# A change to a kernel

A Trainium2 kernel in raw Bass. Each change is traced through the code before it is run; then its result is given, and at the end why.

## The inputs

The reference program's inputs, by name, type and shape:

~~~text
L0_attn_x: float32 [2, 4096, 512]
L0_attn_time_maa_x: float32 [512]
L0_attn_time_maa: float32 [4, 1, 1, 512]
L0_attn_maa_w1: float32 [128, 512]
L0_attn_maa_w2: float32 [4, 32, 512]
L0_attn_decay_w1: float32 [64, 512]
L0_attn_decay_w2: float32 [64, 512]
L0_attn_aaa_w1: float32 [16, 512]
L0_attn_aaa_w2: float32 [16, 512]
L0_attn_kkk_w1: float32 [16, 512]
L0_attn_kkk_w2: float32 [16, 512]
L0_attn_gate_w1: float32 [128, 512]
L0_attn_gate_w2: float32 [128, 512]
L0_attn_ma_w1: float32 [16, 512]
L0_attn_ma_w2: float32 [16, 512]
L0_attn_mk_w1: float32 [16, 512]
L0_attn_mk_w2: float32 [16, 512]
L0_attn_time_decay: float32 [512]
L0_attn_time_faaaa: float32 [512]
L0_attn_time_aaaaa: float32 [512]
L0_attn_time_misc_a: float32 [512]
L0_attn_time_misc_k: float32 [512]
L0_attn_Wr: float32 [512, 512]
L0_attn_Wk: float32 [512, 512]
L0_attn_Wv: float32 [512, 512]
L0_attn_Wo: float32 [512, 512]
L0_attn_ln_w: float32 [512]
L0_attn_ln_b: float32 [512]
L0_ffn_weight_q: int8 [512, 512]
L0_ffn_weight_scale: float32 [512]
L0_ffn_bias: float32 [512]
~~~

## The kernel

This version passes the check below. Parts that the changes do not touch are left out, as marked.

~~~python
from contextlib import ExitStack
import concourse.bass as bass
from concourse import mybir
F32 = mybir.dt.float32
BF16 = mybir.dt.bfloat16
I32 = mybir.dt.int32
ALU = mybir.AluOpType
ACT = mybir.ActivationFunctionType
AX = mybir.AxisListType
P = 128
HS = 32
CHUNK = 32
# ... lines 13 to 24 left out
def count(i, per_tile, k):
    return i * per_tile + k
def rwkv_ffn_kernel(nc, a, out):
    B, T, C = a["x"].shape
    KB = C // P
    QH = P // HS
    NC = TB // CHUNK
    G = KB * B * NC
    GS = KB * B
    TOK = B * TB
    W = KB * TOK
    NT = T // TB
    assert TOK == P and W == 512 and C % P == 0
    with ExitStack() as ctx:
# ... lines 39 to 42 left out
        w_r, w_k, w_v, w_o = (sb(f"w_{n}", [P, KB, C]) for n in "rkvo")
        w_ffn_int = sb("w_ffn_int", [P, KB, C, 2], I32)
        w_ffn = sb("w_ffn", [P, KB, C], BF16)
        w_maa1 = sb("w_maa1", [P, KB, P])
        w_maa2 = sb("w_maa2", [P, 4, C])
        w_hwa = sb("w_hwa", [P, KB, P])
        w_hk = sb("w_hk", [P, KB, P])
        w_gate1 = sb("w_gate1", [P, KB, P])
        w2 = sb("w2", [P, 5, C])
        DEC, AAA, MA, KKK, MK = range(5)
        w_gate2 = sb("w_gate2", [P, C])
        maa_x, faaaa, ln_w, ln_b = (sb(n, [P, KB]) for n in ("maa_x", "faaaa", "ln_w", "ln_b"))
        maa = sb("maa", [P, 4, KB])
# ... lines 56 to 62 left out
        head_f = sb("head_f", [P, KB, P])
# ... lines 64 to 75 left out
        xT = sb("xT", [P, KB, B, TB + 1])
        xx = sb("xx", [P, KB, B, TB])
        mix = sb("mix", [P, KB, B, TB])
        lo = sb("lo", [P, TOK])
        XWA, XK, XV, XRG = range(4)
        xm = [sb(f"xm_{n}", [P, KB, B, TB]) for n in ("wa", "k", "v", "rg")]
        hid = [sb(f"hid_{n}", [P, TOK]) for n in ("wa", "k", "g")]
# ... lines 83 to 96 left out
        def in_spare(groups):
            lo_, hi_ = spare_used[0], spare_used[0] + groups * HS
            assert hi_ <= KB * C * 2
# ... lines 100 to 127 left out
        qT = sb("qT", [P, KB, TOK], BF16)
        x2b = sb("x2b", [P, C])
        o_sb = sb("o_sb", [P, C])
        banks = [ctx.enter_context(nc.psum_tensor(f"bank{n}", [P, 512], F32)) for n in range(8)]
        fb, ob, rb = banks[:3], banks[3], banks[4:]
        MIX_BANK = (2, 0, 2, 2)
# ... lines 134 to 137 left out
        (p_xT, p_lo, p_xm, p_hid, p_hg, p_z, p_a, p_ma, p_mk, p_k, p_kkk, p_ss, p_v, p_r) = (
            sem(f"p_{n}") for n in "xT lo xm hid hg z a ma mk k kkk ss v r".split())
        (v_st1, v_xn, v_xx, v_mix, v_xm, v_sigc, v_w, v_cum, v_kk, v_ss, v_kkn, v_a, v_b, v_k1,
# ... lines 141 to 143 left out
        (a_carry, a_xT, a_lo, a_hid, a_hg, a_z, a_sig, a_a, a_ma, a_mk, a_k, a_sq, a_lnsig, a_p, a_pinv,
         a_lnss, a_rn, a_ew, a_v, a_r) = (
            sem(f"a_{n}") for n in
            "carry xT lo hid hg z sig a ma mk k sq lnsig p pinv lnss rn ew v r".split())
        g_rs1, g_xm, g_k2, g_k3, g_k4, g_b0 = (sem(f"g_{n}") for n in "rs1 xm k2 k3 k4 b0".split())
        (p_sb, p_sk, p_p1, p_p2, p_p3, p_t3, p_et, p_t, p_rhs, p_u, p_s, p_g, p_rk) = (
# ... lines 150 to 155 left out
        g_bl, g_kl, g_qk, g_pt, g_et, g_t0, g_sold = (sem(f"g_{n}") for n in "bl kl qk pt et t0 sold".split())
# ... lines 157 to 167 left out
        ] + [
            (w_ffn_int[:].rearrange("p k n two -> p k (n two)"),
             a["weight_q"].bitcast(I32).rearrange("(k p) n -> p k n", p=P)),
            (w_gate2[:], a["gate_w2"]),
# ... lines 172 to 181 left out
        padded_loads = [
# ... lines 183 to 187 left out
            (w2[0:R1, DEC, :], a["decay_w2"]),
            (w2[LIN:LIN + R2, AAA, :], a["aaa_w2"]),
            (w2[LIN + R2:LIN + 2 * R2, MA, :], a["ma_w2"]),
            (w2[0:R2, KKK, :], a["kkk_w2"]),
            (w2[LIN:LIN + R2, MK, :], a["mk_w2"]),
            (w2[ONE_ROW:ONE_ROW + 1, DEC, :], a["time_decay"]),
            (w2[ONE_ROW:ONE_ROW + 1, AAA, :], a["time_aaaaa"]),
            (w2[ONE_ROW:ONE_ROW + 1, MA, :], a["time_misc_a"]),
            (w2[ONE_ROW:ONE_ROW + 1, MK, :], a["time_misc_k"]),
        ] + [(w_maa2[RG * g:RG * (g + 1), g, :], a["maa_w2"][g]) for g in range(4)]
# ... lines 198 to 208 left out
        def pairs(bank):
            return bank[:].rearrange("p (g j t) -> p g j t", j=2, t=CHUNK)
        def singles(bank, n=0):
            return bank[:, n * GH * HS:(n + 1) * GH * HS].rearrange("p (g t) -> p g t", t=HS)
# ... lines 213 to 215 left out
        def step_part(bank, part):
            return bank[:, 0:U_AT].rearrange("p (g j t) -> p g j t", j=3, t=CHUNK)[:, :, part, :]
        def solutions(bank):
            return bank[:, U_AT:].rearrange("p (g t) -> p g t", t=HS)
# ... lines 220 to 259 left out
        def _(pool):
# ... lines 261 to 265 left out
            pool.memset(w_maa2[:], 0.0).then_inc(zeroed, 1)
            pool.memset(w_hwa[:], 0.0).then_inc(zeroed, 1)
            pool.memset(w_hk[:], 0.0).then_inc(zeroed, 1)
            pool.memset(w2[:], 0.0).then_inc(zeroed, 1)
# ... lines 270 to 305 left out
            def mixed_inputs(i, first, last):
                for n in range(first, last + 1):
                    pool.wait_ge(v_xm, count(i, 4, n + 1))
                    add(xm[n][:], xm[n][:], xT[:, :, :, 1:]).then_inc(g_xm, 1)
            def key_gate(i):
# ... lines 311 to 313 left out
                pool.wait_ge(a_k, count(i, 1, 1))
# ... lines 315 to 337 left out
            def bonus(m):
                pool.wait_ge(v_q, count(m, 1, 1))
                mul(qk, aq[:, :, 1, :], kt[:]).then_inc(g_qk, 1)
# ... lines 341 to 356 left out
            def tile_step(i, mix=True, project=True, solve=True, finish=True):
# ... lines 358 to 363 left out
                if solve:
# ... lines 365 to 369 left out
                    bonus(m)
                if project:
                    key_gate(i)
                if finish:
# ... lines 374 to 376 left out
                if mix:
                    mixed_inputs(j, XWA, XK)
# ... lines 379 to 381 left out
                if finish:
                    norm2_rstd(n)
                if mix:
                    mixed_inputs(j, XV, XRG)
                if finish:
# ... lines 387 to 389 left out
            tile_step(-1, project=False, solve=False, finish=False)
            tile_step(0, solve=False, finish=False)
            tile_step(1, finish=False)
# ... lines 393 to 398 left out
        def _(act):
            def run(out_, in_, func, **kw):
                return nc.scalar.activation(out_, in_, func, **kw)
            def front_transposed(i):
# ... lines 403 to 407 left out
                run(xT[:, :, :, 1:], fb[0][:].rearrange("p (k b t) -> p k b t", k=KB, b=B),
                    ACT.Copy).then_inc(a_xT, 1)
            def low_rank(i):
                act.wait_ge(p_lo, count(i, 1, 1))
                run(lo[:], fb[1][:, 0:TOK], ACT.Tanh).then_inc(a_lo, 1)
            def hidden(i, n):
                act.wait_ge(p_hid, count(i, 2, n + 1))
                bank = fb[n]
                run(hid[n][0:LIN, :], bank[0:LIN, 0:TOK], ACT.Tanh)
                run(hid[n][LIN:, :], bank[LIN:, 0:TOK], ACT.Identity, bias=one_row[LIN:, :]).then_inc(a_hid, 1)
            def gate_hidden(i):
                act.wait_ge(p_hg, count(i, 1, 1))
                run(hid[2][:], fb[1][:, 0:TOK], ACT.Tanh).then_inc(a_hg, 1)
            def keys(i):
                act.wait_ge(p_k, count(i, 1, 1))
                act.wait_ge(g_k4, count(i, 1, 0))
                run(kraw[:], fb[0][:], ACT.Copy).then_inc(a_k, 1)
            def decay_gate(i):
                act.wait_ge(p_z, count(i, 1, 1))
                run(z[:], fb[2][:], ACT.Copy).then_inc(a_z, 1)
                run(sig[:], fb[2][:], ACT.Sigmoid).then_inc(a_sig, 1)
            def squares(i):
                act.wait_ge(v_kk, count(i, 1, 1))
                run(sq[:], kk[:], ACT.Square).then_inc(a_sq, 1)
            def a_gate(i):
                act.wait_ge(p_a, count(i, 1, 1))
                act.wait_ge(v_b, count(i, 1, 0))
                run(ga[:], fb[0][:], ACT.Sigmoid).then_inc(a_a, 1)
            def ma_gate(i):
                act.wait_ge(p_ma, count(i, 1, 1))
                run(gma[:], fb[1][:], ACT.Sigmoid).then_inc(a_ma, 1)
            def mk_gate(i):
                act.wait_ge(p_mk, count(i, 1, 1))
                run(gmk[:], fb[0][:], ACT.Sigmoid).then_inc(a_mk, 1)
# ... lines 442 to 457 left out
            def queries(i):
                act.wait_ge(p_r, count(i, 1, 1))
                act.wait_ge(v_q, count(i, 1, 0))
                run(r_raw, fb[1][:].rearrange("p (g t) -> p g t", t=CHUNK), ACT.Copy).then_inc(a_r, 1)
            def values(i):
                act.wait_ge(p_v, count(i, 1, 1))
                act.wait_ge(v_kept, count(i, 1, 0))
                run(val[:], fb[2][:], ACT.Copy).then_inc(a_v, 1)
# ... lines 466 to 468 left out
            def power1(m, h):
                act.wait_ge(p_p1, count(m, 2, h + 1))
                run(pw[:, half(h), 0, :], singles(rb[h]), ACT.Copy).then_inc(a_p1, 1)
# ... lines 472 to 475 left out
                act.wait_ge(p_u, count(m, STEPS, step(c, h)))
                run(u_sb[:, step_half(h)], solutions(step_bank(c, h)), ACT.Copy).then_inc(a_u, 1)
            def outputs(m, c, h):
                act.wait_ge(v_snew, count(m, STEPS, step(c, h)))
                act.wait_ge(p_yc, count(m, 1, 0))
                run(y_sb[:].rearrange("p (g c t) -> p g c t", c=NC, t=CHUNK)[:, step_half(h), c, :],
                    step_part(step_bank(c, h), OUT), ACT.Copy).then_inc(a_y, 1)
            def output_gate(m):
                act.wait_ge(p_g, count(m, 1, 1))
                act.wait_ge(v_yg, count(m, 1, 0))
                run(gate[:], fb[0][:], ACT.Copy).then_inc(a_g, 1)
            def centred(n):
                act.wait_ge(p_yc, count(n, 1, 1))
                run(ysq[:], ob[:], ACT.Square).then_inc(a_ysq, 1)
                run(yc[:], ob[:], ACT.Copy).then_inc(a_yc, 1)
            def log_variance(n):
                act.wait_ge(p_var, count(n, 1, 1))
                run(gn_rstd[:], ob[:], ACT.Ln, bias=gn_eps[:]).then_inc(a_lnv, 1)
            def inverse_deviation(n):
                act.wait_ge(a_lnv, count(n, 1, 1))
                run(gn_rstd[:], gn_rstd[:], ACT.Exp, scale=-0.5).then_inc(a_rstd, 1)
            def quantised(n):
                act.wait_ge(p_qT, count(n, 1, 1))
                run(qT[:], ob[:].bitcast(BF16)[:, 0:W].rearrange("p (k t) -> p k t", k=KB),
                    ACT.Copy).then_inc(a_qT, 1)
            def tile_step(i, mix=True, project=True, solve=True, finish=True):
                j, m, n = i + 1, i - 1, i - 2
                if finish:
# ... lines 504 to 527 stand in the diff
                if project:
                    logarithms(i)
                if solve:
                    power(m, 1, p_p3, a_p3)
                if finish:
                    inverse_deviation(n)
                if project:
                    queries(i)
                    exponentials(i)
                    key_decay(i)
                if solve:
                    cross(m, 0)
                    cross(m, 1)
                if project:
                    values(i)
                if mix:
                    front_transposed(j)
                    low_rank(j)
                if solve:
                    for h in range(2):
                        solution(m, 0, h)
                    output_gate(m)
                    for h in range(2):
                        outputs(m, 0, h)
                if project:
                    gate_hidden(i)
                if solve:
                    for h in range(2):
# ... lines 556 to 558 left out
                if mix:
                    for h in range(2):
                        hidden(j, h)
                if finish:
# ... lines 563 to 565 left out
            tile_step(-1, project=False, solve=False, finish=False)
            tile_step(0, solve=False, finish=False)
            tile_step(1, finish=False)
# ... lines 569 to 574 left out
        def _(dve):
# ... lines 576 to 588 left out
            def normalised(i):
                dve.wait_ge(g_rs1, count(i, 1, 1))
                dve.wait_ge(p_xT, count(i, 1, 0))
                V.tensor_scalar(xn[:], xin[:], mv1[:, 0:1], rs1[:, 1:2], ALU.subtract,
                                ALU.mult).then_inc(v_xn, 1)
            def shift_mix(i):
# ... lines 595 to 597 left out
                for k in range(KB):
# ... lines 599 to 601 left out
            def mixed_inputs(i, first, last):
                for n in range(first, last + 1):
                    dve.wait_ge(p_xm, count(i, 4, n + 1))
                    g = (1, 2, 3, 0)[n]
                    bank = fb[MIX_BANK[n]]
                    for k in range(KB):
                        ins = V.scalar_tensor_tensor(
                            xm[n][:, k], bank[:, k * TOK:(k + 1) * TOK].rearrange("p (b t) -> p b t", b=B),
                            maa[:, g, k:k + 1], xx[:, k], ALU.add, ALU.mult)
                    ins.then_inc(v_xm, 1)
            def removal_keys(i):
                dve.wait_ge(p_kkk, count(i, 1, 1))
                dve.wait_ge(a_k, count(i, 1, 1))
                tt(kk[:], fb[1][:], kraw[:], ALU.add).then_inc(v_kk, 1)
            def decay_sums(i):
                dve.wait_ge(a_sig, count(i, 1, 1))
                V.tensor_scalar(lnsig[:], sig[:], SIG_FLOOR, None, ALU.max).then_inc(v_sigc, 1)
                V.tensor_tensor_scan(cum[:], chunk_reset[:], sig[:], 0.0, ALU.mult, ALU.add).then_inc(v_cum, 1)
            def key_norm(i):
                dve.wait_ge(p_ss, count(i, 1, 1))
                V.tensor_scalar(rn[:], fb[2][:], KK_FLOOR, None, ALU.max).then_inc(v_ss, 1)
# ... lines 623 to 632 left out
            def removal_directions(i):
                dve.wait_ge(a_rn, count(i, 1, 1))
                dve.wait_ge(v_kk, count(i, 1, 1))
# ... lines 636 to 651 left out
            def token_major_values(m):
                dve.wait_ge(a_v, count(m, 1, 1))
# ... lines 654 to 660 left out
            def masked(out_, bank, mask):
                return tt(out_.rearrange("p g j t -> p g (j t)"),
                          bank[:].rearrange("p (g j) -> p g j", j=2 * CHUNK),
# ... lines 664 to 695 left out
            def bonus(m):
                dve.wait_ge(p_rk, count(m, 1, 1))
                dve.wait_ge(g_z3, count(m, 1, 0))
                tt(by_chunk(rkv), by_chunk(fb[1]), val_kept, ALU.mult).then_inc(v_rkv, 1)
            def head_norm(n):
# ... lines 701 to 703 left out
                for k in range(KB):
# ... lines 705 to 722 left out
                V.tensor_scalar(rs2[:, 0:1], mv2[:, 1:2], LN_EPS, None, ALU.add).then_inc(v_st2, 1)
            def quantise(n):
                dve.wait_ge(g_rs2, count(n, 1, 1))
                V.tensor_scalar(x2n[:], xres[:], mv2[:, 0:1], rs2[:, 1:2], ALU.subtract, ALU.mult).then_inc(v_x2n, 1)
                dve.wait_ge(v_x2n, count(n, 1, 1))
                V.tensor_reduce(qs[:, 0:1], x2n[:], AX.X, ALU.max, apply_absolute_value=True).then_inc(v_qs, 1)
                dve.wait_ge(v_qs, count(n, 3, 1))
                V.tensor_scalar(qs[:, 1:2], qs[:, 0:1], Q_EPS, 1.0 / 127.0, ALU.max, ALU.mult).then_inc(v_qs, 1)
                dve.wait_ge(v_qs, count(n, 3, 2))
                V.reciprocal(qs[:, 2:3], qs[:, 1:2]).then_inc(v_qs, 1)
                dve.wait_ge(v_qs, count(n, 3, 3))
                V.tensor_scalar(x2n[:], x2n[:], qs[:, 2:3], ROUND, ALU.mult, ALU.add).then_inc(v_q1, 1)
                dve.wait_ge(v_q1, count(n, 1, 1))
                V.tensor_scalar(q_bf[:], x2n[:], ROUND, 127.0, ALU.subtract, ALU.min).then_inc(v_q2, 1)
            def feed_forward(n):
                dve.wait_ge(p_ffn, count(n, 1, 1))
                V.scalar_tensor_tensor(o_sb[:], ob[:], qs[:, 1:2], ffn_scale[:], ALU.mult,
                                       ALU.mult).then_inc(v_ffn, 1)
            def tile_step(i, mix=True, project=True, solve=True, finish=True):
                j, m, n = i + 1, i - 1, i - 2
                if solve:
                    enter(m)
                    scores_b(m, 0)
                    token_major_values(m)
                    scores_b(m, 1)
                if mix:
                    norm_input(j)
                if solve:
# ... lines 751 to 765 stand in the diff
                    transpose_power(m, 0, a_p2, v_p2T)
                    add_power(m, 0, v_t1)
                if project:
                    key_norm(i)
                if solve:
                    transpose_power(m, 1, a_p2, v_p2T)
                    add_power(m, 1, v_t1)
                    transpose_power(m, 0, a_p3, v_p3T)
                    add_power(m, 0, v_t2)
                if project:
                    key_decay(i)
                if solve:
                    transpose_power(m, 1, a_p3, v_p3T)
                    add_power(m, 1, v_t2)
                    half_inverse(m, 0)
                if finish:
                    head_norm(n)
                if solve:
                    half_inverse(m, 1)
                if project:
                    removal_directions(i)
                if mix:
                    shift_mix(j)
                if solve:
                    inverse(m, 0)
                if finish:
                    gate_heads(n)
                if mix:
                    mixed_inputs(j, XWA, XWA)
                if solve:
                    inverse(m, 1)
                    right_hand_sides(m, 0, 0)
                    bonus(m)
                    right_hand_sides(m, 0, 1)
                if mix:
                    mixed_inputs(j, XK, XK)
                if solve:
                    update_state(m, 0, 0)
                if mix:
                    mixed_inputs(j, XV, XV)
                if finish:
# ... lines 807 to 811 left out
                if mix:
                    mixed_inputs(j, XRG, XRG)
                if finish:
# ... lines 815 to 817 left out
                if solve:
                    for h in range(2):
                        update_state(m, 1, h)
                if finish:
                    feed_forward(n)
            dve.wait_ge(loaded, ALL_LOADED)
            dve.wait_ge(const_done, 1)
            V.tensor_copy(w_ffn[:], w_ffn_int[:, :, :, 0])
            for k in range(KB):
                V.tensor_scalar(head_f[:, k, :], head_ones[:], faaaa[:, k:k + 1], None, ALU.mult)
            V.tensor_scalar(head_avg[:], head_ones[:], 1.0 / HS, None, ALU.mult).then_inc(dve_const, 1)
            dve.wait_ge(dve_const, 1)
            tt(head_center[:], ident[:], head_avg[:], ALU.subtract).then_inc(const_done, 1)
            tile_step(-1, project=False, solve=False, finish=False)
            tile_step(0, solve=False, finish=False)
            tile_step(1, finish=False)
            with dve.Fori(2, NT - 1) as i:
                tile_step(i)
            tile_step(NT - 1, mix=False)
            tile_step(NT, mix=False, project=False)
            tile_step(NT + 1, mix=False, project=False, solve=False)
        @block.tensor
        def _(pe):
            mm = nc.tensor.matmul
            def full(bank, weights, x, blocks, n=TOK):
                for o in blocks:
                    for k in range(KB):
# ... lines 845 to 852 stand in the diff
            def systems(groups):
                return [(n, g, quad(h)) for n, g in groups for h in range(QH)]
            def half_systems(h):
                return systems([(n, GH * h + n) for n in range(GH)])
            def part_systems(h, part):
                return half_systems(h)[part * GH * QH // 2:(part + 1) * GH * QH // 2]
            def step_systems(c, h):
                return systems([(j, (SH * h + j) * NC + c) for j in range(SH)])
            def hold():
                pe.sem_inc(pe_turns, 1)
            def transposed_input(i):
                pe.wait_ge(v_xn, count(i, 1, 1))
                pe.wait_ge(a_mk, count(i, 1, 0))
                for k in range(KB):
                    ins = nc.tensor.transpose(fb[0][:, k * TOK:(k + 1) * TOK], xn[:, k * P:(k + 1) * P], ident[:])
                ins.then_inc(p_xT, 1)
            def low_rank(i):
# ... lines 870 to 884 stand in the diff
                if n == 1:
                    pe.wait_ge(a_hg, count(i, 1, 0))
                full(fb[n], w, x, [0]).then_inc(p_hid, 1)
            def keys(i, blocks):
                if blocks[0] == 0:
                    pe.wait_ge(a_hid, count(i, 2, 1))
                    pe.wait_ge(g_xm, count(i, 4, XK + 1))
# ... lines 892 to 916 stand in the diff
                    pe.wait_ge(a_ma, count(i, 1, 1))
                ins = full(fb[1], w_r, xm[XRG], blocks)
                if blocks[-1] == KB - 1:
                    ins.then_inc(p_r, 1)
            def gate_hidden(i):
                pe.wait_ge(v_rkv, count(i, 1, 0))
                full(fb[1], w_gate1, xm[XRG], [0]).then_inc(p_hg, 1)
            def values(i, blocks):
                if blocks[0] == 0:
                    pe.wait_ge(g_xm, count(i, 4, XV + 1))
                    pe.wait_ge(v_ss, count(i, 1, 1))
# ... lines 928 to 943 stand in the diff
                             aq[q, g].rearrange("p j t -> p (j t)"), start=True, stop=True)
                return ins
            def scores_b(m, h, part):
                if h == 0 and part == 0:
                    pe.wait_ge(v_q, count(m, 1, 1))
                    pe.wait_ge(a_y, count(m, STEPS, 0))
                    hold()
                ins = scores(rb[h], h, part, bt)
                if part == 1:
                    ins.then_inc(p_sb, 1)
            def scores_k(m, h, part):
                if h == 0 and part == 0:
                    pe.wait_ge(v_k, count(m, 1, 1))
                    hold()
                ins = scores(rb[2 + h], h, part, kt)
                if part == 1:
                    ins.then_inc(p_sk, 1)
            def power1(m, h):
                pe.wait_ge(g_pt, count(m, 2, h + 1))
                pe.wait_ge(v_pm, count(m, 2, h + 1))
                hold()
                for n, g, q in half_systems(h):
                    ins = mm(rb[h][q, HS * n:HS * n + HS], pt[q, g, :], pm[q, g, 0, :], start=True, stop=True)
                ins.then_inc(p_p1, 1)
            def square_and_apply(m, h, part, transposed, inverse_so_far, done):
                if part == 0:
                    pe.wait_ge(transposed, count(m, 2, h + 1))
# ... lines 971 to 1001 left out
            def from_values(m, c, h):
                bank = step_bank(c, h)
# ... lines 1004 to 1009 left out
                for j, g, q in step_systems(c, h):
                    mm(bank[q, 3 * CHUNK * j:3 * CHUNK * (j + 1)], vT[q, g, :], km[q, g].rearrange("p j t -> p (j t)"),
                       start=(j == 0), stop=False, skip_group_check=True)
            def from_state(m, c, h):
                bank, old = step_bank(c, h), state[c % 2]
                pe.wait_ge(v_state, count(m, STEPS, step(c, h)))
                hold()
                for j, g, q in step_systems(c, h):
                    ins = mm(bank[q, 3 * CHUNK * j:3 * CHUNK * j + 2 * CHUNK], old[q, SH * h + j, :],
                             aq[q, g].rearrange("p j t -> p (j t)"), start=False, stop=False, skip_group_check=True)
                ins.then_inc(p_rhs, 1)
            def solve_step(m, c, h):
                bank = step_bank(c, h)
                pe.wait_ge(v_t, count(m, 2, h + 1))
                pe.wait_ge(v_rhs, count(m, STEPS, step(c, h)))
                hold()
                for j, g, q in step_systems(c, h):
                    ins = mm(bank[q, U_AT + HS * j:U_AT + HS * (j + 1)], pw[q, g, 1, :], rhs_sb[q, SH * h + j, :],
                             start=False, stop=True, skip_group_check=True)
                ins.then_inc(p_u, 1)
            def from_solutions(m, c, h):
                bank = step_bank(c, h)
                if c == 0 and h == 0:
                    pe.wait_ge(v_blT, count(m, 1, 1))
                pe.wait_ge(a_u, count(m, STEPS, step(c, h)))
                hold()
                for j, g, q in step_systems(c, h):
                    ins = mm(bank[q, 3 * CHUNK * j + CHUNK:3 * CHUNK * (j + 1)], u_sb[q, SH * h + j, :],
                             pm[q, g, 1:3].rearrange("p j t -> p (j t)"), start=False, stop=True,
                             skip_group_check=True)
                ins.then_inc(p_s, 1)
            def centre_heads(n):
                pe.wait_ge(a_y, count(n, STEPS, STEPS))
                pe.wait_ge(v_ffn, count(n, 1, 0))
                mm(ob[:], head_center[:], y_sb[:], start=True, stop=True).then_inc(p_yc, 1)
            def head_variance(n):
                pe.wait_ge(a_yc, count(n, 1, 1))
                mm(ob[:], head_avg[:], ysq[:], start=True, stop=True).then_inc(p_var, 1)
            def project_out(n, blocks):
                if blocks[0] == 0:
                    pe.wait_ge(v_yg, count(n, 1, 1))
                for k in blocks:
                    ins = mm(ob[:], yc[:, k * TOK:(k + 1) * TOK], w_o[:, k, :], start=(k == 0), stop=(k == KB - 1))
                if blocks[-1] == KB - 1:
                    ins.then_inc(p_o, 1)
            def quantised(n):
                pe.wait_ge(v_q2, count(n, 1, 1))
                for k in range(KB):
                    ins = nc.tensor.transpose(ob[:].bitcast(BF16)[:, k * TOK:(k + 1) * TOK],
                                              q_bf[:, k * P:(k + 1) * P], ident_bf[:])
                ins.then_inc(p_qT, 1)
            def feed_forward(n):
                pe.wait_ge(a_qT, count(n, 1, 1))
                for k in range(KB):
                    ins = mm(ob[:], qT[:, k, :], w_ffn[:, k, :], start=(k == 0), stop=(k == KB - 1))
# ... lines 1065 to 1216 stand in the diff
            tile_step(-1, project=False, solve=False, finish=False)
            tile_step(0, solve=False, finish=False)
            tile_step(1, finish=False)
            with pe.Fori(2, NT - 1) as i:
                tile_step(i)
            tile_step(NT - 1, mix=False)
            tile_step(NT, mix=False, project=False)
            tile_step(NT + 1, mix=False, project=False, solve=False)
def kernel(**inputs):
    import numpy as np
    import concourse.bacc as bacc
    from concourse.bass_utils import run_bass_kernel_spmd
    def turned(v):
        return np.ascontiguousarray(np.asarray(v).T)
    def by_channel(v):
        v = np.asarray(v)
        v = v.reshape(*v.shape[:-1], v.shape[-1] // P, P)
        return np.ascontiguousarray(np.moveaxis(v, -1, 0))
    given = {n.removeprefix("L0_attn_").removeprefix("L0_ffn_"): np.asarray(v) for n, v in inputs.items()}
    laid = {}
    for n, v in given.items():
        if n in ("maa_w1", "decay_w1", "aaa_w1", "kkk_w1", "gate_w1", "ma_w1", "mk_w1", "Wr", "Wk", "Wv", "Wo",
                 "weight_q"):
            v = turned(v)
        elif n == "time_maa":
            v = by_channel(v.reshape(4, -1))
        elif n in ("time_maa_x", "time_faaaa", "ln_w", "ln_b"):
            v = by_channel(v)
# ... lines 1245 to 1256 left out
~~~

## The check

Each version is built for the chip and then run in the instruction-level simulator with its race detector on. The run must end, and the outputs must be finite and agree with the reference within bounds. A version can fail by a data race, a semaphore race, a deadlock, NaN or inf, wrong values, a read of memory that it has not written, or a refusal by the build. The simulator fills memory that was never written with NaN and refuses most reads of bytes that still belong to an earlier tile.

## Change 1, to the kernel above

~~~diff
--- before.py
+++ after.py
@@ -504,24 +504,20 @@
                     centred(n)
                 if project:
                     keys(i)
-                if solve:
-                    power1(m, 0)
-                if project:
                     squares(i)
-                if solve:
-                    power1(m, 1)
-                if project:
                     decay_gate(i)
                     a_gate(i)
                 if solve:
+                    power1(m, 0)
+                if project:
+                    ma_gate(i)
+                if solve:
+                    power1(m, 1)
+                if project:
+                    mk_gate(i)
+                if solve:
                     power(m, 0, p_p2, a_p2)
-                if project:
-                    ma_gate(i)
-                if solve:
                     power(m, 1, p_p2, a_p2)
-                if project:
-                    mk_gate(i)
-                if solve:
                     power(m, 0, p_p3, a_p3)
                 if finish:
                     log_variance(n)
@@ -751,15 +747,16 @@
                     scores_k(m, 0)
                 if project:
                     removal_keys(i)
+                if mix:
+                    normalised(j)
                 if solve:
                     scores_k(m, 1)
+                if project:
+                    decay_sums(i)
+                if solve:
                     transpose_power(m, 0, a_p1, v_p1T)
-                if mix:
-                    normalised(j)
-                if solve:
                     transpose_power(m, 1, a_p1, v_p1T)
                 if project:
-                    decay_sums(i)
                     key_gate(i)
                 if solve:
                     token_major_keys(m)
@@ -845,8 +842,8 @@
                         ins = mm(bank[:, o * n:(o + 1) * n], weights[:, k, o * P:(o + 1) * P],
                                  x[:, k].rearrange("p b t -> p (b t)"), start=(k == 0), stop=(k == KB - 1))
                 return ins
-            def second(bank, weights, hidden):
-                for o in range(KB):
+            def second(bank, weights, hidden, blocks):
+                for o in blocks:
                     ins = mm(bank[:, o * TOK:(o + 1) * TOK], weights[:, o * P:(o + 1) * P], hidden[:],
                              start=True, stop=True)
                 return ins
@@ -870,15 +867,18 @@
                 pe.wait_ge(v_mix, count(i, 1, 1))
                 pe.wait_ge(a_r, count(i, 1, 0))
                 full(fb[1], w_maa1, mix, [0]).then_inc(p_lo, 1)
-            def mixed_input(i, n):
-                if n == XWA:
-                    pe.wait_ge(a_lo, count(i, 1, 1))
-                    pe.wait_ge(a_v, count(i, 1, 0))
-                if n == XV:
-                    pe.wait_ge(v_xm, count(i, 4, XWA + 1))
-                if n == XRG:
-                    pe.wait_ge(v_xm, count(i, 4, XV + 1))
-                second(fb[MIX_BANK[n]], w_maa2[:, (1, 2, 3, 0)[n], :], lo).then_inc(p_xm, 1)
+            def mixed_input(i, n, blocks):
+                if blocks[0] == 0:
+                    if n == XWA:
+                        pe.wait_ge(a_lo, count(i, 1, 1))
+                        pe.wait_ge(a_v, count(i, 1, 0))
+                    if n == XV:
+                        pe.wait_ge(v_xm, count(i, 4, XWA + 1))
+                    if n == XRG:
+                        pe.wait_ge(v_xm, count(i, 4, XV + 1))
+                ins = second(fb[MIX_BANK[n]], w_maa2[:, (1, 2, 3, 0)[n], :], lo, blocks)
+                if blocks[-1] == KB - 1:
+                    ins.then_inc(p_xm, 1)
             def hidden(i, n):
                 x, w = ((xm[XWA], w_hwa), (xm[XK], w_hk))[n]
                 pe.wait_ge(g_xm, count(i, 4, n + 1))
@@ -892,25 +892,40 @@
                 ins = full(fb[0], w_k, xm[XK], blocks)
                 if blocks[-1] == KB - 1:
                     ins.then_inc(p_k, 1)
-            def removal_keys(i):
-                pe.wait_ge(a_hid, count(i, 2, 2))
-                second(fb[1], w2[:, KKK, :], hid[1]).then_inc(p_kkk, 1)
-            def decay_gate(i):
-                pe.wait_ge(v_xm, count(i, 4, XRG + 1))
-                second(fb[2], w2[:, DEC, :], hid[0]).then_inc(p_z, 1)
-            def a_gate(i):
-                pe.wait_ge(a_k, count(i, 1, 1))
-                second(fb[0], w2[:, AAA, :], hid[0]).then_inc(p_a, 1)
-            def ma_gate(i):
-                pe.wait_ge(v_kk, count(i, 1, 1))
-                second(fb[1], w2[:, MA, :], hid[0]).then_inc(p_ma, 1)
+            def removal_keys(i, blocks):
+                if blocks[0] == 0:
+                    pe.wait_ge(a_hid, count(i, 2, 2))
+                ins = second(fb[1], w2[:, KKK, :], hid[1], blocks)
+                if blocks[-1] == KB - 1:
+                    ins.then_inc(p_kkk, 1)
+            def decay_gate(i, blocks):
+                if blocks[0] == 0:
+                    pe.wait_ge(v_xm, count(i, 4, XRG + 1))
+                ins = second(fb[2], w2[:, DEC, :], hid[0], blocks)
+                if blocks[-1] == KB - 1:
+                    ins.then_inc(p_z, 1)
+            def a_gate(i, blocks):
+                if blocks[0] == 0:
+                    pe.wait_ge(a_k, count(i, 1, 1))
+                ins = second(fb[0], w2[:, AAA, :], hid[0], blocks)
+                if blocks[-1] == KB - 1:
+                    ins.then_inc(p_a, 1)
+            def ma_gate(i, blocks):
+                if blocks[0] == 0:
+                    pe.wait_ge(v_kk, count(i, 1, 1))
+                ins = second(fb[1], w2[:, MA, :], hid[0], blocks)
+                if blocks[-1] == KB - 1:
+                    ins.then_inc(p_ma, 1)
             def key_norm(i):
                 pe.wait_ge(a_sq, count(i, 1, 1))
                 pe.wait_ge(a_sig, count(i, 1, 1))
                 mm(fb[2][:], head_ones[:], sq[:], start=True, stop=True).then_inc(p_ss, 1)
-            def mk_gate(i):
-                pe.wait_ge(a_a, count(i, 1, 1))
-                second(fb[0], w2[:, MK, :], hid[1]).then_inc(p_mk, 1)
+            def mk_gate(i, blocks):
+                if blocks[0] == 0:
+                    pe.wait_ge(a_a, count(i, 1, 1))
+                ins = second(fb[0], w2[:, MK, :], hid[1], blocks)
+                if blocks[-1] == KB - 1:
+                    ins.then_inc(p_mk, 1)
             def queries(i, blocks):
                 if blocks[0] == 0:
                     pe.wait_ge(g_xm, count(i, 4, XRG + 1))
@@ -928,16 +943,21 @@
                 ins = full(fb[2], w_v, xm[XV], blocks)
                 if blocks[-1] == KB - 1:
                     ins.then_inc(p_v, 1)
-            def bonus(m):
-                pe.wait_ge(g_qk, count(m, 1, 1))
-                for k in range(KB):
+            def bonus(m, blocks):
+                if blocks[0] == 0:
+                    pe.wait_ge(g_qk, count(m, 1, 1))
+                for k in blocks:
                     ins = mm(fb[1][:, k * TOK:(k + 1) * TOK], head_f[:, k, :],
                              qk[:, k * B * NC:(k + 1) * B * NC].rearrange("p g t -> p (g t)"),
                              start=True, stop=True)
-                ins.then_inc(p_rk, 1)
-            def output_gate(m):
-                pe.wait_ge(a_hg, count(m, 1, 1))
-                second(fb[0], w_gate2, hid[2]).then_inc(p_g, 1)
+                if blocks[-1] == KB - 1:
+                    ins.then_inc(p_rk, 1)
+            def output_gate(m, blocks):
+                if blocks[0] == 0:
+                    pe.wait_ge(a_hg, count(m, 1, 1))
+                ins = second(fb[0], w_gate2, hid[2], blocks)
+                if blocks[-1] == KB - 1:
+                    ins.then_inc(p_g, 1)
             def scores(bank, h, part, keys_):
                 for n, g, q in part_systems(h, part):
                     ins = mm(bank[q, 64 * n:64 * n + 64], keys_[q, g, :],
@@ -1065,152 +1085,163 @@
                 ins.then_inc(p_ffn, 1)
             def tile_step(i, mix=True, project=True, solve=True, finish=True):
                 j, m, n = i + 1, i - 1, i - 2
+                if project:
+                    keys(i, [0])
+                    keys(i, [1])
+                    keys(i, [2])
+                    keys(i, [3])
                 if solve:
                     scores_b(m, 0, 0)
-                if project:
-                    keys(i, [0])
+                if finish:
+                    centre_heads(n)
                 if solve:
                     scores_b(m, 0, 1)
-                if finish:
-                    centre_heads(n)
+                if project:
+                    removal_keys(i, [0, 1])
                 if solve:
                     scores_b(m, 1, 0)
+                if project:
+                    removal_keys(i, [2, 3])
+                if solve:
                     scores_b(m, 1, 1)
                 if project:
-                    keys(i, [1])
+                    decay_gate(i, [0, 1])
+                    decay_gate(i, [2, 3])
                 if solve:
                     scores_k(m, 0, 0)
-                if project:
-                    keys(i, [2])
-                if solve:
                     scores_k(m, 0, 1)
-                if project:
-                    keys(i, [3])
+                if finish:
+                    head_variance(n)
                 if solve:
                     scores_k(m, 1, 0)
                 if project:
-                    removal_keys(i)
+                    a_gate(i, [0, 1])
+                    a_gate(i, [2, 3])
                 if solve:
                     scores_k(m, 1, 1)
                 if project:
-                    decay_gate(i)
+                    ma_gate(i, [0, 1])
                 if solve:
                     power1(m, 0)
-                if finish:
-                    head_variance(n)
+                if project:
+                    ma_gate(i, [2, 3])
+                    key_norm(i)
                 if solve:
                     power1(m, 1)
                 if project:
-                    a_gate(i)
+                    mk_gate(i, [0, 1])
                 if solve:
                     power2(m, 0, 0)
                 if project:
-                    ma_gate(i)
+                    mk_gate(i, [2, 3])
                 if solve:
                     power2(m, 0, 1)
                 if project:
-                    key_norm(i)
+                    queries(i, [0])
                 if solve:
                     power2(m, 1, 0)
+                if project:
+                    queries(i, [1])
+                if solve:
                     power2(m, 1, 1)
-                if project:
-                    mk_gate(i)
-                if solve:
                     power3(m, 0, 0)
                 if project:
-                    queries(i, [0])
+                    queries(i, [2])
                 if solve:
                     power3(m, 0, 1)
                 if project:
-                    queries(i, [1])
+                    queries(i, [3])
                 if solve:
                     power3(m, 1, 0)
                 if project:
-                    queries(i, [2])
+                    values(i, [0])
                 if solve:
                     power3(m, 1, 1)
                     half_inverse(m, 0)
                 if project:
-                    queries(i, [3])
-                    values(i, [0])
+                    values(i, [1])
                 if solve:
                     half_inverse(m, 1)
                 if project:
-                    values(i, [1])
+                    values(i, [2])
                 if solve:
                     cross(m, 0)
                 if project:
-                    values(i, [2])
+                    values(i, [3])
                 if solve:
                     cross(m, 1)
-                if project:
-                    values(i, [3])
                 if mix:
                     transposed_input(j)
+                    low_rank(j)
                 if solve:
                     from_values(m, 0, 0)
                 if mix:
-                    low_rank(j)
+                    mixed_input(j, XWA, [0, 1])
                 if solve:
                     inverse(m, 0)
                 if mix:
-                    mixed_input(j, XWA)
+                    mixed_input(j, XWA, [2, 3])
+                    mixed_input(j, XK, [0, 1])
                 if solve:
                     from_values(m, 0, 1)
                 if mix:
-                    mixed_input(j, XK)
-                if solve:
+                    mixed_input(j, XK, [2, 3])
+                if solve:
+                    bonus(m, [0, 1])
                     inverse(m, 1)
-                    bonus(m)
+                    bonus(m, [2, 3])
+                if finish:
+                    project_out(n, [0])
+                if solve:
                     from_state(m, 0, 0)
-                if finish:
-                    project_out(n, [0])
-                if solve:
                     from_state(m, 0, 1)
                 if finish:
                     project_out(n, [1])
                 if solve:
                     from_values(m, 1, 0)
                 if mix:
-                    mixed_input(j, XV)
+                    mixed_input(j, XV, [0, 1])
+                    mixed_input(j, XV, [2, 3])
                 if solve:
                     solve_step(m, 0, 0)
+                    solve_step(m, 0, 1)
                 if finish:
                     project_out(n, [2])
                 if solve:
-                    solve_step(m, 0, 1)
                     from_values(m, 1, 1)
                 if finish:
                     project_out(n, [3])
+                if solve:
+                    from_solutions(m, 0, 0)
                 if mix:
                     pe.wait_ge(v_xm, count(j, 4, XK + 1))
                 if solve:
-                    from_solutions(m, 0, 0)
-                    output_gate(m)
+                    output_gate(m, [0, 1])
                     from_solutions(m, 0, 1)
+                    output_gate(m, [2, 3])
+                    from_state(m, 1, 0)
                 if project:
                     gate_hidden(i)
                 if solve:
-                    from_state(m, 1, 0)
-                if mix:
-                    mixed_input(j, XRG)
-                if solve:
                     from_state(m, 1, 1)
+                if mix:
+                    mixed_input(j, XRG, [0, 1])
+                if solve:
+                    solve_step(m, 1, 0)
+                if mix:
+                    mixed_input(j, XRG, [2, 3])
+                if solve:
                     pe.wait_ge(a_g, count(m, 1, 1))
-                    solve_step(m, 1, 0)
+                    solve_step(m, 1, 1)
                 if mix:
                     hidden(j, 0)
                 if solve:
-                    solve_step(m, 1, 1)
+                    from_solutions(m, 1, 0)
+                    from_solutions(m, 1, 1)
                 if mix:
                     hidden(j, 1)
-                if solve:
-                    from_solutions(m, 1, 0)
                 if finish:
                     quantised(n)
-                if solve:
-                    from_solutions(m, 1, 1)
-                if finish:
                     feed_forward(n)
             pe.wait_ge(loaded, ALL_LOADED)
             pe.wait_ge(const_done, 2)
~~~

### Trace

1. The hunks in order.
 - ACT `tile_step`: `power1`, `squares`, `decay_gate`, `a_gate`, `ma_gate`, `mk_gate` and `power(p2)` change order. Semaphores p_p1, v_kk, p_z, p_a, p_ma, p_mk, p_p2; buffers z, sig, ga, gma, gmk, pw.
 - DVE `tile_step`: `normalised(j)` and `decay_sums(i)` move earlier (xn, lnsig, cum).
 - PE `second` takes `blocks`.
 - PE `mixed_input`, `removal_keys`, `decay_gate`, `a_gate`, `ma_gate`, `mk_gate`, `bonus` and `output_gate` are split: waits on block 0, increment on block KB-1 (fb[0..2]).
 - PE `tile_step` is reordered.

2. Split counts. W = 512 and TOK = 128 give KB = 4, so `[0, 1]` holds the wait and `[2, 3]` the increment. Every pair in `tile_step` appears once, so each of p_kkk, p_z, p_a, p_ma, p_mk, p_rk and p_g rises by 1 per tile, and p_xm by 4, as `count(i, 4, n + 1)` expects. All callers of `second` pass blocks; `hidden` uses `full`.

3. Does splitting break accumulation? Each matmul in `second` and in `bonus` has `start=True, stop=True`. The Trainium skill's PSUM page says `first_mm` clears bits over the bank, not data, so finished columns survive. Between the halves only other banks are written: rb, or ob for `project_out`. No fb bank gets an open accumulation group between two halves.

4. fb[0] round one tile. `hidden(j,0)`, then `keys` behind `pe.wait_ge(a_hid, count(i, 2, 1))`; `a_gate` behind a_k; `mk_gate` behind a_a; `transposed_input` behind `a_mk, count(j,1,0)`, which is tile i; `mixed_input` XK follows the XWA wait on a_lo, which rests on v_mix and so on the copy out of fb[0]; `output_gate` behind `v_xm, count(j, 4, XK + 1)`. That wait now stands after `from_solutions(m,0,0)` but still before `output_gate`. The a_g wait moved behind `solve_step(m,1,0)`, yet stays ahead of `hidden(j, 0)`, the next fb[0] write.

5. fb[1] and fb[2]. `removal_keys` waits a_hid 2, `ma_gate` v_kk, `queries` a_ma, `low_rank` a_r, `bonus` comes after the a_lo wait, `gate_hidden` waits v_rkv, and `hidden(j,1)` waits a_hg. On fb[2]: `decay_gate` waits v_xm 4, `key_norm` a_sig (after the z copy on the same queue), `values` v_ss, XWA a_v, XV v_xm 1, XRG v_xm 3. Every wait is kept.

6. Without mix (i = NT-1), is `bonus(m, [0, 1])`, now ahead of `inverse(m, 1)`, still after ACT's read of fb[1] in `queries(i)`? `inverse(m, 0)` still precedes it, and ACT copies `cross` after `queries`. The waits inside `inverse` are left out, so that link cannot be quoted; `inverse` consuming the copied cross term is the natural reading.

7. Front-half cycle check, with i in the loop. PE starts with `keys` 0 to 3, whose a_hid and g_xm come from the previous step. ACT's `centred(n)` needs p_yc, and `centre_heads` follows `scores_b(m,0,0)`. ACT `keys` gives a_k. DVE needs p_sb, then p_sk of half 0, then p_kkk; PE issues these before `a_gate` and `ma_gate`. DVE then gives v_kk, which releases PE's `ma_gate` and ACT's `squares`. ACT's `decay_gate` and `a_gate` need p_z and p_a, both issued before `ma_gate`.

8. Next, PE `power1(m,0)` needs v_pm and g_pt, not any later ACT work in print. PE `key_norm` needs a_sq and a_sig; ACT runs both before `power1(m,0)`. ACT's `ma_gate` sits between the two power1 copies and PE finishes `ma_gate` before `power1(m,1)`. PE `mk_gate` needs a_a, which is ahead of power1 on ACT.

9. Can `mk_gate` halves trap ACT? `mk_gate(i, [2, 3])` follows `power2(m,0,0)`, which waits v_p1T of half 0. DVE's order is `removal_keys`, `normalised(j)`, `scores_k(m,1)`, `decay_sums(i)`, `transpose_power(m,0)`. The last needs a_p1 of half 0, which ACT gives before `mk_gate`; `decay_sums` needs a_sig, already given. ACT's p2 copies come after `mk_gate`, and PE's `power3(m,0,0)` after `power2(m,1,1)`. The chain advances.

10. New overwrites from earlier issue. ACT now writes z and sig after v_kk(i) rather than after power1. v_kk is raised after all of the previous step's DVE work on a FIFO queue, so DVE readers are finished. gma is guarded by `act.wait_ge(g_k4, count(i, 1, 0))` for the Pool side. lnsig and cum are written after a_sig(i), behind the previous tile's ACT work. xn keeps `p_xT, count(i, 1, 0)`.

11. Middle section. `low_rank(j)` now precedes `from_values(m,0,0)`. It needs v_mix; on DVE before `shift_mix` stand `half_inverse` and `removal_directions`, none fed by `from_values`. XWA's first half before `inverse(m,0)` needs a_lo and a_v only. DVE's `bonus` comes before `right_hand_sides(m,0,1)`, and PE issues both bonus halves before `from_state`.

12. Tail: is there a cycle at XRG? PE's p_xm for XRG now follows `solve_step(m,1,0)`, which waits v_rhs. Were DVE's `right_hand_sides(m,1,0)` after `mixed_inputs(j, XRG, XRG)`, the two would wait for ever. Its place lies in lines 807 to 811 or 815 to 817, left out. The second gap stands between a finish call and a separate `if solve:`, so a solve call ending there would have joined that block; the first gap fits. This suggests no cycle but is not a quoted line.

13. `gate_hidden(i)` follows both `output_gate` halves, so hid[2] is read before ACT rewrites it. It precedes both XRG halves, so DVE's rewrite of xm[XRG], gated by p_xm, follows its last read. `hidden(j,1)` after `from_solutions(m,1,1)` still matches ACT's order of outputs, then hidden.

14. PE's order over the rb banks is unchanged, and so are the `hold()` increments per step. At i = -1, 0 and 1 the flags drop whole pairs, never half of one.

15. Forecast: no printed line shows a fault. The riskiest spots are XRG's second half behind `solve_step(m,1,0)`, closed only by inference about an unseen line, and z/sig written earlier, closed by `act.wait_ge(v_kk, count(i, 1, 1))` in `squares`. A pass is expected, with deadlock as the main alternative.

Verdict before the run: it passes the check (chance of passing: 80 in 100).

### Result

The version passed the check.

## Why change 1 passed

A near version deadlocked:

~~~text
DeadlockException: Deadlock detected!
simulate(): machine quiescent with 10 timeline(s) still parked — deadlock:
  The program has branches, so an instruction said to be still to come may never run.
  Core 0: DVE is stuck at I-1064 (EventSemaphore, just before kernel.py:578): p_kkk (Sem119) is 0 and must be >= 1. Nothing found on this core adds to it.
  Core 0: ACT is stuck at I-600 (Activation, kernel.py:401): v_kk (Sem131) is 0 and must be >= 1. DVE I-1065 (TensorTensor, kernel.py:578) would add 1, but comes 1 instruction after I-1064, where DVE is stuck; 3 more instructions would add to it.
[cut]
~~~

From that version to this one (the hunks that bear on the fault; 2 others are left out):

~~~diff
--- before.py
+++ after.py
@@ -1101,14 +1098,14 @@
                     scores_b(m, 0, 1)
                 if project:
-                    removal_keys,(i, [0, 1])
+                    removal_keys(i, [0, 1])
                 if solve:
                     scores_b(m, 1, 0)
                 if project:
-                    removal_keys,(i, [2, 3])
+                    removal_keys(i, [2, 3])
                 if solve:
                     scores_b(m, 1, 1)
                 if project:
-                    decay_gate,(i, [0, 1])
-                    decay_gate,(i, [2, 3])
+                    decay_gate(i, [0, 1])
+                    decay_gate(i, [2, 3])
                 if solve:
                     scores_k(m, 0, 0)
@@ -1119,23 +1116,23 @@
                     scores_k(m, 1, 0)
                 if project:
-                    a_gate,(i, [0, 1])
-                    a_gate,(i, [2, 3])
+                    a_gate(i, [0, 1])
+                    a_gate(i, [2, 3])
                 if solve:
                     scores_k(m, 1, 1)
                 if project:
-                    ma_gate,(i, [0, 1])
+                    ma_gate(i, [0, 1])
                 if solve:
                     power1(m, 0)
                 if project:
-                    ma_gate,(i, [2, 3])
+                    ma_gate(i, [2, 3])
                     key_norm(i)
                 if solve:
                     power1(m, 1)
                 if project:
-                    mk_gate,(i, [0, 1])
+                    mk_gate(i, [0, 1])
                 if solve:
                     power2(m, 0, 0)
                 if project:
-                    mk_gate,(i, [2, 3])
+                    mk_gate(i, [2, 3])
                 if solve:
                     power2(m, 0, 1)
@@ -1191,7 +1188,7 @@
                     mixed_input(j, XK, [2, 3])
                 if solve:
-                    bonus,(m, [0, 1])
+                    bonus(m, [0, 1])
                     inverse(m, 1)
-                    bonus,(m, [2, 3])
+                    bonus(m, [2, 3])
                 if finish:
                     project_out(n, [0])
@@ -1220,7 +1217,7 @@
                     pe.wait_ge(v_xm, count(j, 4, XK + 1))
                 if solve:
-                    output_gate,(m, [0, 1])
+                    output_gate(m, [0, 1])
                     from_solutions(m, 0, 1)
-                    output_gate,(m, [2, 3])
+                    output_gate(m, [2, 3])
                     from_state(m, 1, 0)
                 if project:
~~~

The change turns eight whole PE blocks into halves and spreads them through `tile_step`. The easiest break is a half that does not run, or an increment that no half reaches.

In this version both halves are real calls. `removal_keys(i, [0, 1])` takes the wait on a_hid. `removal_keys(i, [2, 3])` meets `if blocks[-1] == KB - 1:` with KB = 4 and runs `ins.then_inc(p_kkk, 1)`, so p_kkk rises once per tile. The other split blocks do the same.

The near version had `removal_keys,(i, [0, 1])`. The comma makes a Python tuple that is built and dropped: no matmul and no increment. Its message matches: p_kkk "is 0 and must be >= 1. Nothing found on this core adds to it." DVE parks at I-1064, before `tt(kk[:], fb[1][:], kraw[:], ALU.add).then_inc(v_kk, 1)`, and ACT's I-600 then waits for v_kk, likely in `squares`.

The same comma dropped the decay, a, ma and mk gates, the bonus and the output gate; those hangs were masked by the first (not run alone).

The deciding rule comes from the code: a wait needs an increment that is emitted. Two hunks of that diff are not printed, but in the printed code only PE's `removal_keys` adds to p_kkk.

On a chip. No chip run of this version is shown, and a pass in the simulator leaves that open.

The trace in hindsight. Step 2 decided it: each pair is called once, so p_kkk, p_z, p_a, p_ma, p_mk, p_rk and p_g each rise by 1 per tile, and p_xm by 4. Steps 7 to 9 add that the new ACT and DVE orders advance with PE.

Step 10 is false in "after v_kk(i) rather than after power1": the old ACT order ran `squares`, with its v_kk wait, before `decay_gate` too, so z was behind both. Only the place behind power1 was given up; the closure by v_kk stands. Step 3 is false in "or ob for `project_out`": no `project_out` call stands between the two halves of any split block, though its conclusion about the fb banks is not affected.

Steps 6 and 12 rested on left-out lines, the waits of `inverse` and the place of DVE's later `right_hand_sides`; step 9 also took the unprinted body of `power2` as natural. The pass settles these in the simulator: no race on fb[1], no cycle at XRG.

To carry over. When a block is split into partial calls, check that each part is really called, not left as `name,(args)`, and that exactly one part reaches the increment its waiters count.
